# A change to a kernel

A Trainium2 kernel in raw Bass. Each change is traced through the code before it is run; then its result is given, and at the end why.

## The inputs

The reference program's inputs, by name, type and shape:

~~~text
x: float32 [8, 256, 256]
itok_B_6_14: int32 [8]
condB_dt: float32 [8]
L0_cond_ln_g: float32 [256]
L0_cond_ln_b: float32 [256]
L0_cond_subj_emb: float32 [32, 64]
L0_cond_hyp_w1: float32 [64, 128]
L0_cond_hyp_b1: float32 [128]
L0_cond_hyp_w2: float32 [128, 128]
L0_cond_hyp_b2: float32 [128]
L0_cond_sty_w1: float32 [128, 64]
L0_cond_sty_b1: float32 [64]
L0_cond_sty_w2: float32 [64, 512]
L0_cond_sty_b2: float32 [512]
L0_cond_router_w: float32 [256, 8]
L0_cond_exp_w1: float32 [8, 256, 1024]
L0_cond_exp_b1: float32 [8, 1024]
L0_cond_exp_w2: float32 [8, 1024, 256]
L0_cond_exp_b2: float32 [8, 256]
L1_cond_A_grid: float32 [2, 256, 256]
L1_cond_B_grid: float32 [3, 256, 256]
~~~

## The kernel

This version passes the check below. Parts that the changes do not touch are left out, as marked.

~~~python
from contextlib import ExitStack
import numpy as np
import concourse.bass as bass
from concourse import mybir
ALU = mybir.AluOpType
ACT = mybir.ActivationFunctionType
F32 = mybir.dt.float32
F32R = mybir.dt.float32r
BF16 = mybir.dt.bfloat16
I32 = mybir.dt.int32
AX_X = mybir.AxisListType.X
P = 128
NB, T, D = 8, 256, 256
N = NB * T
NJ = N // P
KD = D // P
E, FF, TOPK = 8, 1024, 2
S_SUB, SE, SH = 32, 64, 128
FB = FF // P
ST = 256
TB = ST // P
NS = N * TOPK // ST + E - 1
NC = NS * TB
BANKS = FB // 2
EMPTY = 8192.0
C_IDENT = 0
C_PART = C_IDENT + P
C_BEFORE = C_PART + 2
C_EXPERT = C_BEFORE + P
C_SLOT = C_EXPERT + NJ * E
C_FRONT = C_SLOT + NS * E
C_D1 = C_FRONT
C_D2 = C_D1 + KD * T
C_EDGE = C_D2 + KD * T
C_ALL = C_EDGE + 24
def stencil(n):
    d1, d2 = np.zeros((n, n)), np.zeros((n, n))
    for i in range(1, n - 1):
        d1[i, i - 1], d1[i, i + 1] = -0.5, 0.5
        d2[i, i - 1], d2[i, i], d2[i, i + 1] = 1, -2, 1
    d1[0, :3] = [-1.5, 2, -0.5]
    d1[-1, -3:] = [0.5, -2, 1.5]
    d2[0, :4] = [2, -5, 4, -1]
    d2[-1, -4:] = [-1, 4, -5, 2]
    return d1, d2
def constants():
# ... lines 47 to 50 left out
    c[:, C_EXPERT:C_EXPERT + NJ * E] = np.tile(np.arange(E), NJ)
# ... lines 52 to 63 left out
SMALL = {}
# ... lines 65 to 69 left out
SMALL_ALL = sum(v[1] for v in SMALL.values())
def pack(inputs):
    out = np.zeros((P, SMALL_ALL), np.float32)
    for name, (rows, cols, at) in SMALL.items():
        a = np.asarray(inputs["L0_cond_" + name])
        if name == "router_w":
            a = a.reshape(KD, P, E).transpose(1, 0, 2)
        elif a.ndim == 1 and cols > 1:
            a = a.reshape(cols, P).T
        out[:rows, at:at + cols] = a.reshape(rows, cols)
    return out
def moe_then_stencil(nc, x, ids, dt, exp_w1, exp_b1, exp_w2, exp_b2, a_grid, b_grid, small, consts, out):
    h_rows = nc.dram_tensor("h_rows", (N, D), F32, kind="Internal").ap()
    y_rows = nc.dram_tensor("y_rows", (TOPK * N, D), F32, kind="Internal").ap()
    ctx = ExitStack()
    with ctx:
        def sb(name, shape, dt_=F32):
            return ctx.enter_context(nc.sbuf_tensor(name, shape, dt_))
        def sem(name):
            return ctx.enter_context(nc.semaphore(name))
        psum = ctx.enter_context(nc.psum_tensor("psum", [P, 8, 512], F32))
        banks = [psum[:, i, :] for i in range(8)]
# ... lines 92 to 100 left out
        b2_all = sb("b2_all", [P, E, D])
# ... lines 102 to 106 left out
        edge_w = sb("edge_w", [P, 2, 2 * KD, 8])
        edge_t = sb("edge_t", [P, KD, 8])
        with ExitStack() as phase:
            def own(name, shape, dt_=F32):
                return phase.enter_context(nc.sbuf_tensor(name, shape, dt_))
# ... lines 112 to 124 left out
        with ExitStack() as phase:
            def own(name, shape, dt_=F32):
                return phase.enter_context(nc.sbuf_tensor(name, shape, dt_))
# ... lines 128 to 198 left out
        def part(name):
            rows, cols, at = SMALL[name]
            return small_sb[0:rows, at:at + cols]
# ... lines 202 to 205 left out
        with ExitStack() as phase:
            def own(name, shape, dt_=F32):
                return phase.enter_context(nc.sbuf_tensor(name, shape, dt_))
            Y1, Y2, F0, FV, FD, GG, GF, PA, PB, CC, U1, U2, PP, PQ, SM, OUT = (
                [own(f"{n}_{par}", [P, 4 * D])[:, :] for par in range(2)]
                for n in ("t_y1", "t_y2", "t_f0", "t_f", "t_fd", "t_keep", "t_kept", "t_a0f", "t_b2f", "t_d1b2f",
                          "t_u1", "t_b0f", "t_pf", "t_qf", "t_cols", "t_out"))
            edge_p = own("edge_p", [P, 2, 2, 4, 2, 4])
        x_in = [sem(f"x_in{i}") for i in range(4)]
        ident_in, cst_in = sem("ident_in"), sem("cst_in")
# ... lines 216 to 238 left out
        rank_ok = sem("rank_ok")
        tok_ok = sem("tok_ok")
        ohrow_ok = sem("ohrow_ok")
        perm_mm = sem("perm_mm")
        e_ok = sem("e_ok")
        w1_in = [sem(f"w1_in{i}") for i in range(2)]
        w2_in = [sem(f"w2_in{i}") for i in range(2)]
        w1_hi, w1_lo, w2_hi, w2_lo = sem("w1_hi"), sem("w1_lo"), sem("w2_hi"), sem("w2_lo")
        first_lo = sem("first_lo")
        h_hi, h_lo = sem("h_hi"), sem("h_lo")
        b1_ok = sem("b1_ok")
        l1_done, relu_ok, hid_hi, hid_lo, l2_done = (sem("l1_done"), sem("relu_ok"), sem("hid_hi"),
                                                     sem("hid_lo"), sem("l2_done"))
        pool_go = sem("pool_go")
        tr_done, y_ok = sem("tr_done"), sem("y_ok")
        src_ok, dst_ok = sem("src_ok"), sem("dst_ok")
        rows_in = [sem(f"rows_in{i}") for i in range(2)]
        y_out = [sem(f"y_out{i}") for i in range(2)]
        y_in = [sem(f"y_in{i}") for i in range(2)]
        t_f, t_u2, t_p, t_q = (sem(n) for n in ("t_f", "t_u2", "t_p", "t_q"))
        t_u1, t_s, t_gf, t_mm, t_relu = (sem(n) for n in ("t_u1", "t_s", "t_gf", "t_mm", "t_relu"))
        t_keep, t_fd = sem("t_keep"), sem("t_fd")
        out_dma = [sem(f"out_dma{i}") for i in range(2)]
        grids_ok = sem("grids_ok")
        x_tok = x.rearrange("b (q p) d -> p (b q) d", p=P)
        out_tok = out.rearrange("b (q p) d -> p (b q) d", p=P)
        h_rows_tok = h_rows.rearrange("(j p) d -> p j d", p=P)
        y_rows_tok = y_rows.rearrange("(c j p) d -> c p j d", c=TOPK, p=P)
        w1_of = exp_w1.rearrange("e (k p) f -> p e k f", p=P)
        w2_of = exp_w2.rearrange("e (p b) d -> p e (b d)", b=FB)
        block = ctx.enter_context(nc.Block())
        NPAIR = NB // 2
        LOOP = range(1, (NS - 1) // 2)
        assert NS % 2 == 1
        @block.sync
        def _(sp):
            for i in range(4):
                sp.dma_start(x_sb[:, 4 * i:4 * i + 4, :], x_tok[:, 4 * i:4 * i + 4, :]).then_inc(x_in[i], 16)
            for b in range(NB):
                sp.wait_ge(htok_ok, b + 1)
                for j in range(2 * b, 2 * b + 2):
                    sp.dma_start(h_rows_tok[:, j, :].rearrange("p (k n) -> p k n", k=KD),
                                 h_tok[:, j, :, 0:P]).then_inc(hrows_out, 16)
            def weights(s, par, ring):
                e = sp.value_load(e_idx[0:1, bass.DynSlice(s, 1)], min_val=0, max_val=E - 1)
                if ring:
                    sp.wait_ge(w1_hi, s - 1)
                    sp.wait_ge(w1_lo, s - 1)
                sp.dma_start(w1_raw[par].rearrange("p (k f) -> p k f", k=KD),
                             w1_of[:, bass.DynSlice(e, 1), :, :].rearrange("p e k f -> p (e k) f")
                             ).then_inc(w1_in[par], 16)
                if ring:
                    sp.wait_ge(w2_hi, s - 1)
                    sp.wait_ge(w2_lo, s - 1)
                sp.dma_start(w2_raw[par], w2_of[:, bass.DynSlice(e, 1), :].rearrange("p e n -> p (e n)")
                             ).then_inc(w2_in[par], 16)
            sp.wait_ge(e_ok, 1)
            sp.wait_ge(back_t, NB)
            weights(0, 0, False)
            weights(1, 1, False)
            with sp.Fori(1, LOOP.stop) as m:
                for par in range(2):
                    weights(2 * m + par, par, True)
            weights(NS - 1, 0, True)
            sp.wait_ge(l2_done, NS)
            for par in range(2):
                sp.wait_ge(y_out[par], 32 * ((NS + 1 - par) // 2))
            for g in range(NPAIR):
                if g >= 2:
                    sp.wait_ge(t_f, g - 1)
                for c, buf in enumerate((Y1, Y2)):
                    sp.dma_start(buf[g % 2].rearrange("p (j d) -> p j d", j=4),
                                 y_rows_tok[c, :, 4 * g:4 * g + 4, :]).then_inc(y_in[g % 2], 16)
            for g in range(NPAIR):
                sp.wait_ge(t_relu, g + 1)
                sp.dma_start(out_tok[:, 4 * g:4 * g + 4, :],
                             OUT[g % 2].rearrange("p (j d) -> p j d", j=4)).then_inc(out_dma[g % 2], 16)
            for par in range(2):
                sp.wait_ge(out_dma[par], 16 * (NPAIR // 2))
            sp.wait_ge(hrows_out, 16 * NJ)
        @block.scalar
        def _(act):
            def load(dst, src, s):
                act.dma_start(dst, src).then_inc(s, 16)
            load(id_i[:, :], ids.rearrange("(a b) -> a b", a=1).partition_broadcast(S_SUB), sty_in)
            load(small_sb[:, :], small, sty_in)
            load(cst[:, 0:C_BEFORE], consts[:, 0:C_BEFORE], ident_in)
            load(cst[:, C_BEFORE:C_FRONT], consts[:, C_BEFORE:C_FRONT], cst_in)
            act.wait_ge(sty_in, 32)
            act.wait_ge(sty_pe, 1)
            act.activation(se_t[:, :], banks[1][0:SE, 0:NB], ACT.Copy).then_inc(sty_act, 1)
            act.wait_ge(sty_pe, 2)
            act.activation(hy1[:, :], banks[1][:, 8:8 + NB], ACT.Relu, bias=hb1[:, 0:1]).then_inc(sty_act, 1)
            act.wait_ge(sty_pe, 3)
            act.activation(hy2[:, :], banks[1][:, 16:16 + NB], ACT.Identity, bias=hb2[:, 0:1]).then_inc(sty_act, 1)
            act.wait_ge(sty_pe, 4)
            act.activation(sy1[:, :], banks[1][0:SH // 2, 24:24 + NB], ACT.Relu,
                           bias=sbi1[:, 0:1]).then_inc(sty_act, 1)
            act.wait_ge(sty_pe, 5)
            for c in range(4):
                last = act.activation(sty[:, c, :], banks[1][:, 32 + 8 * c:40 + 8 * c], ACT.Identity,
                                      bias=sbi2[:, c:c + 1])
            last.then_inc(sty_act, 1)
            def front(b):
                act.wait_ge(fwd_t, b + 1)
                for k in range(KD):
                    last = act.activation(h_pre[:, k, T * b:T * b + T], banks[4 + b % 2][:, T * k:T * k + T],
                                          ACT.Identity, bias=ln_offset[:, k:k + 1], scale=ln_gain[:, k:k + 1])
                last.then_inc(pre_ok, 1)
            def styled(b):
                act.wait_ge(aff_ok, b + 1)
                for k in range(KD):
                    last = act.activation(hT[:, k, T * b:T * b + T], h_pre[:, k, T * b:T * b + T], ACT.Identity,
                                          bias=aff_b[:, b, k:k + 1], scale=aff_a[:, b, k:k + 1])
                last.then_inc(ht_ok, 1)
            def rows(b):
                act.wait_ge(back_t, b + 1)
                at = 6 if b % 2 == 0 else 2
                act.activation(h_tok[:, 2 * b:2 * b + 2, :, :],
                               psum[:, at:at + 2, 0:KD * (P + E)].rearrange("p j (k n) -> p j k n", k=KD),
                               ACT.Copy).then_inc(htok_ok, 1)
# ... lines 360 to 381 left out
            act.activation(e2[:, :], gap[:, :], ACT.Exp).then_inc(e2_ok, 1)
            def split_w1(s, par, landed, first=False):
                act.wait_ge(w1_in[par], landed)
                if not first:
                    act.wait_ge(l1_done, BANKS * (s - 1))
                act.activation(w_split[:, 0, par, 0, :].rearrange("p (k b f) -> p k b f", k=KD, b=FB),
                               w1_raw[par].rearrange("p (k f b) -> p k b f", k=KD, b=FB),
                               ACT.Copy).then_inc(w1_hi, 1)
            def split_w2(s, par, landed, first=False):
                act.wait_ge(w2_in[par], landed)
                if not first:
                    act.wait_ge(l2_done, s - 1)
                act.activation(w_split[:, 1, par, 0, :], w2_raw[par], ACT.Copy).then_inc(w2_hi, 1)
            def split_h(s, par, first=False, bank=6):
                act.wait_ge(tr_done, s + 1)
                if not first:
                    act.wait_ge(l1_done, BANKS * (s - 1))
                act.activation(slot_h[:, par, 0, :, :], banks[bank].rearrange("p (k n) -> p k n", k=KD),
                               ACT.Copy).then_inc(h_hi, 1)
            def step(s, par, landed, begin=BANKS, last_slot=False):
                e = act.value_load(e_idx[0:1, bass.DynSlice(s, 1)], min_val=0, max_val=E - 1)
                act.activation(b1_cur[:, par, :],
# ... lines 404 to 408 left out
                for bank in range(BANKS):
                    act.wait_ge(l1_done, BANKS * s + bank + 1)
                    if begin > 0 or bank >= 2:
                        act.wait_ge(hid_lo, BANKS * s + bank - 1)
                    for i in range(2):
                        blk = 2 * bank + i
# ... lines 415 to 431 left out
            def relu_out(g):
                act.wait_ge(t_mm, g + 1)
                if g >= 2:
                    act.wait_ge(out_dma[g % 2], 16 * (g // 2))
                act.activation(OUT[g % 2].rearrange("p (i q d) -> p q i d", i=2, q=2),
                               psum[:, 2 * g:2 * g + 2, :].rearrange("p q (i d) -> p q i d", i=2),
                               ACT.Relu).then_inc(t_relu, 1)
            act.wait_ge(grids_ok, 1)
            act.wait_ge(l2_done, NS)
            act.wait_ge(y_ok, NS)
            def keep(g):
                if g >= 2:
                    act.wait_ge(t_gf, g - 1)
                for i in range(2):
                    last = act.activation(GG[g % 2][:, 512 * i:512 * i + 512],
                                          grid[:, 3, :, :].rearrange("p q d -> p (q d)"), ACT.Identity,
                                          bias=ones8[:, 0:1], scale=dt_n[:, 2 * g + i:2 * g + i + 1])
                last.then_inc(t_keep, 1)
# ... lines 450 to 465 left out
        def _(pool):
            pool.memset(half[:, :], -0.5).then_inc(half_set, 1)
            pool.wait_ge(half_set, 1)
            def number(out, pattern):
                pool.iota(out, pattern=pattern, base=0, channel_multiplier=0,
                          allow_small_or_imprecise_dtypes=True).then_inc(iota_ok, 1)
            for i in range(NB + 3):
                if i < NB:
                    pool.wait_ge(var1_ok, i + 1)
                    pool.tensor_tensor(rs1[:, 2 * i:2 * i + 2], var1[:, 2 * i:2 * i + 2], half[:, 0:2],
                                       ALU.pow).then_inc(rs1_ok, 1)
                if i == 0:
                    number(tile_of[:, :], [[1, TOPK * NJ]])
                    number(col_of[:, :, :], [[1, NC], [0, TOPK * NJ]])
                if i == NB:
                    number(row_of[:, :, :], [[1, P], [0, TOPK * NJ]])
                if i >= 3:
                    pool.wait_ge(var2_ok, i - 2)
                    pool.tensor_tensor(rs2[:, i - 3, :], var2[:, i - 3, :], half[:, 0:KD],
                                       ALU.pow).then_inc(rs2_ok, 1)
            def gather(s, par, ring):
                pool.wait_ge(src_ok, s + 1)
                if ring:
                    pool.wait_ge(tr_done, s - 1)
                pool.sem_inc(pool_go, 1)
                for t in range(TB):
                    pool.indirect_dma_start(
                        out=gathered[:, par, t, :], out_offset=None, in_=h_rows,
                        in_offset=bass.IndirectOffsetOnAxis(ap=src_cur[:, par, t:t + 1], axis=0),
                    ).then_inc(rows_in[par], 16)
            def scatter(s, par):
                pool.wait_ge(y_ok, s + 1)
                pool.wait_ge(dst_ok, s + 1)
                pool.sem_inc(pool_go, 1)
                for t in range(TB):
                    pool.indirect_dma_start(
                        out=y_rows, out_offset=bass.IndirectOffsetOnAxis(ap=dst_cur[:, par, t:t + 1], axis=0),
                        in_=y_sb[:, par, t, :], in_offset=None, bounds_check=TOPK * N - 1, oob_is_err=False,
                    ).then_inc(y_out[par], 16)
            def high(s, par, ring):
                for bank in range(BANKS):
                    pool.wait_ge(relu_ok, BANKS * s + bank + 1)
                    if ring and bank == 0:
                        pool.wait_ge(l2_done, s - 1)
                    pool.sem_inc(pool_go, 1)
                    pool.tensor_scalar(hid[:, par, 0, 2 * bank:2 * bank + 2, :], relu[:, bank % 2, :, :],
                                       1.0, 0.0, ALU.mult, ALU.add).then_inc(hid_hi, 1)
            pool.wait_ge(w1_hi, 1)
            pool.tensor_tensor(w_split[:, 0, 0, 1, :].rearrange("p (k b f) -> p k b f", k=KD, b=FB),
                               w1_raw[0].rearrange("p (k f b) -> p k b f", k=KD, b=FB),
                               w_split[:, 0, 0, 0, :].rearrange("p (k b f) -> p k b f", k=KD, b=FB).bitcast(F32),
                               ALU.subtract).then_inc(first_lo, 1)
            pool.wait_ge(hrows_out, 16 * NJ)
            gather(0, 0, False)
            gather(1, 1, False)
            for s in range(2):
                gather(s + 2, s, True)
                high(s, s, False)
            with pool.Fori(1, LOOP.stop) as m:
                for par in range(2):
                    s = 2 * m + par
                    gather(s + 2, par, True)
                    high(s, par, True)
                    scatter(s - 2, par)
            high(NS - 1, 0, True)
            scatter(NS - 3, 0)
            scatter(NS - 2, 1)
            scatter(NS - 1, 0)
            for g in range(NPAIR):
                par = g % 2
                f = FD[par].rearrange("p (i n) -> p i n", i=2)
                pool.wait_ge(t_f, g + 1)
                pool.wait_ge(t_keep, g + 1)
                if g >= 2:
                    pool.wait_ge(t_mm, g - 1)
                pool.tensor_tensor(GF[par], GG[par], FV[par], ALU.mult).then_inc(t_gf, 1)
                pool.wait_ge(t_fd, g + 1)
                jobs = [(U2, grid[:, 2:3, :, :].rearrange("p a q d -> p a (q d)"), t_u2)]
                if g < NPAIR - 1:
                    jobs += [(PP, gr[:, 0:1, :], t_p), (PQ, gr[:, 1:2, :], t_q)]
                for dst, by, done in jobs:
                    pool.tensor_tensor(dst[par].rearrange("p (i n) -> p i n", i=2), by.broadcast_to([P, 2, 512]), f,
                                       ALU.mult).then_inc(done, 1)
        @block.tensor
        def _(pe):
            pe.wait_ge(sty_in, 32)
            pe.wait_ge(sty_dve, 1)
            pe.matmul(banks[1][0:SE, 0:NB], emb[:, :], oh_s[:, :], start=True, stop=True).then_inc(sty_pe, 1)
            pe.wait_ge(sty_act, 1)
            pe.matmul(banks[1][:, 8:8 + NB], hw1[:, :], se_t[:, :], start=True, stop=True).then_inc(sty_pe, 1)
            pe.wait_ge(sty_act, 2)
            pe.matmul(banks[1][:, 16:16 + NB], hw2[:, :], hy1[:, :], start=True, stop=True).then_inc(sty_pe, 1)
            pe.wait_ge(sty_act, 3)
            pe.matmul(banks[1][0:SH // 2, 24:24 + NB], sw1[:, :], hy2[:, :], start=True, stop=True).then_inc(sty_pe, 1)
            pe.wait_ge(sty_act, 4)
            for c in range(4):
                last = pe.matmul(banks[1][:, 32 + 8 * c:40 + 8 * c], sw2[:, P * c:P * c + P], sy1[:, :],
                                 start=True, stop=True)
            last.then_inc(sty_pe, 1)
            pe.wait_ge(ident_in, 16)
            def forward(b):
                pe.wait_ge(z_ok, b + 1)
                if b >= 2:
                    pe.wait_ge(pre_ok, b - 1)
                for k in range(KD):
                    for q in range(2):
                        last = pe.transpose(banks[4 + b % 2][:, T * k + P * q:T * k + P * q + P],
                                            z[:, (2 * b + q) % 4, P * k:P * k + P], ident)
                last.then_inc(fwd_t, 1)
            def back(b):
                pe.wait_ge(ht_ok, b + 1)
                if b >= 2:
                    pe.wait_ge(htok_ok, b - 1)
                for q in range(2):
                    for k in range(KD):
                        at = (P + E) * k
                        last = pe.matmul(banks[(6 if b % 2 == 0 else 2) + q][:, at:at + P + E],
                                         hT[:, k, T * b + P * q:T * b + P * q + P], eye_rw[:, k, :],
                                         start=True, stop=True)
                last.then_inc(back_t, 1)
# ... lines 586 to 593 left out
            rank = banks[2][:, 0:NJ * E]
            pe.matmul(rank, before_bf[:, :], m_bf[:, :, :].rearrange("p j e -> p (j e)"), start=True, stop=False)
            for d in range(1, NJ):
                pe.matmul(rank[:, E * d:NJ * E], ones_bf[:, :],
                          m_bf[:, 0:NJ - d, :].rearrange("p j e -> p (j e)"), start=False, stop=(d == NJ - 1))
            for j in range(NJ):
                last = pe.matmul(banks[3][:, 0:E], ones_bf[:, :], m_bf[:, j, :], start=(j == 0), stop=(j == NJ - 1))
            last.then_inc(rank_ok, 1)
            pe.wait_ge(tok_ok, 1)
            for t in range(TOPK * NJ):
                if t % NJ == 0:
                    pe.wait_ge(ohrow_ok, t // NJ + 1)
                last = pe.matmul(banks[1][:, 128:128 + 2 * NC], oh_row[:, :, t],
                                 tok[:, :, :, t].rearrange("p a n -> p (a n)"),
                                 start=(t == 0), stop=(t == TOPK * NJ - 1))
            last.then_inc(perm_mm, 1)
            def turn(s, par, mr, first=False, bank=6):
                pe.wait_ge(rows_in[par], mr)
                if not first:
                    pe.wait_ge(h_hi, s)
                    pe.wait_ge(h_lo, s)
                for k in range(KD):
                    for t in range(TB):
                        last = pe.transpose(banks[bank][:, ST * k + P * t:ST * k + P * t + P],
                                            gathered[:, par, t, P * k:P * k + P], ident)
                last.then_inc(tr_done, 1)
            PARTS = ((0, 0), (0, 1), (1, 0))
            def layer1(s, par, first=False):
                pe.wait_ge(w1_hi, s + 1)
                pe.wait_ge(w1_lo, s + 1)
                pe.wait_ge(h_hi, s + 1)
                pe.wait_ge(h_lo, s + 1)
                for blk in range(FB):
                    bank = blk // 2
                    if blk % 2 == 0 and not first:
                        pe.wait_ge(relu_ok, BANKS * s + bank - 3)
                    n = 0
                    for k in range(KD):
                        for w, h in PARTS:
                            at = (k * FB + blk) * P
                            last = pe.matmul(banks[bank][:, ST * (blk % 2):ST * (blk % 2) + ST],
                                             w_split[:, 0, par, w, at:at + P], slot_h[:, par, h, k, :],
                                             start=(n == 0), stop=(n == 3 * KD - 1))
                            n += 1
                    if blk % 2:
                        last.then_inc(l1_done, 1)
            def layer2(s, par, ring):
                pe.wait_ge(w2_hi, s + 1)
                pe.wait_ge(w2_lo, s + 1)
                pe.wait_ge(hid_lo, BANKS * (s + 1))
                if ring:
                    pe.wait_ge(y_ok, s - 1)
                for t in range(TB):
                    n = 0
                    for blk in range(FB):
                        for h, w in PARTS:
                            last = pe.matmul(banks[4 + par][:, D * t:D * t + D],
                                             hid[:, par, h, blk, P * t:P * t + P],
                                             w_split[:, 1, par, w, D * blk:D * blk + D],
                                             start=(n == 0), stop=(n == 3 * FB - 1))
                            n += 1
                last.then_inc(l2_done, 1)
            turn(0, 0, 32, first=True)
            turn(1, 1, 32, first=True, bank=7)
            layer1(0, 0, first=True)
            layer1(1, 1)
            turn(2, 0, 64)
            layer2(0, 0, False)
            layer1(2, 0)
            turn(3, 1, 64)
            layer2(1, 1, False)
            with pe.Fori(1, LOOP.stop) as m:
                layer1(2 * m + 1, 1)
                turn(2 * m + 2, 0, 32 * m + 64)
                layer2(2 * m, 0, True)
                layer1(2 * m + 2, 0)
                turn(2 * m + 3, 1, 32 * m + 64)
                layer2(2 * m + 1, 1, True)
            layer2(NS - 1, 0, True)
            def rows_mm(g, q, w, v, k, start=False, stop=False):
                v = v.rearrange("p (i q d) -> p q i d", i=2, q=2)
                return pe.matmul(banks[2 * g + q].rearrange("p (i d) -> p i d", i=2), w, v[:, k, :, :],
                                 start=start, stop=stop)
            def along_rows(g, col, u):
                for q in range(2):
                    for k in range(2):
                        at = col + T * k + P * q
                        rows_mm(g, q, cst[:, at:at + P], u[g % 2], k)
            for g in range(NPAIR + 1):
                if g >= 1:
                    pe.wait_ge(t_s, g)
                    for q in range(2):
                        last = rows_mm(g - 1, q, ident, SM[(g - 1) % 2], q, stop=True)
                    last.then_inc(t_mm, 1)
                if g < NPAIR:
                    pe.wait_ge(t_gf, g + 1)
                    for q in range(2):
                        rows_mm(g, q, ident, GF[g % 2], q, start=True)
                    pe.wait_ge(t_u2, g + 1)
                    along_rows(g, C_D2, U2)
# ... lines 694 to 696 left out
        def _(dve):
            steps = [0]
            def link(ins):
                steps[0] += 1
                ins.then_inc(chain, 1)
                dve.wait_ge(chain, steps[0])
            link(dve.memset(ones8[:, :], 1.0))
            def front(i):
# ... lines 705 to 739 left out
                if do_tok:
                    dve.tensor_scalar(var1[:, 2 * i:2 * i + 2], mv1[:, 2 * i:2 * i + 2, 1], 1e-5, None,
                                      ALU.add).then_inc(var1_ok, 1)
                if do_chan:
                    dve.tensor_scalar(var2[:, chan, :], mv2[:, chan, :, 1], 1e-8, None, ALU.add).then_inc(var2_ok, 1)
                if do_aff:
                    dve.tensor_tensor(aff_b[:, aff, :], sty[:, KD:2 * KD, aff], aff_m[:, aff, :],
# ... lines 747 to 771 left out
            def spread(v):
                return v.rearrange("p (j a) -> p j a", a=1).broadcast_to([P, NJ, E])
# ... lines 774 to 783 left out
            dve.tensor_tensor(gap[:, :], mx[:, 1, :], mx[:, 0, :], ALU.subtract).then_inc(gap_ok, 1)
            dve.tensor_tensor(m_bf[:, :, :], oh[:, 0, :, :], oh[:, 1, :, :], ALU.add).then_inc(m_ok, 1)
            dve.wait_ge(e2_ok, 1)
            link(dve.tensor_scalar(den[:, :], e2[:, :], 1.0, None, ALU.add))
# ... lines 788 to 798 left out
            link(dve.tensor_reduce(e_sum[:, :], e_cmp[:, :, :], AX_X, ALU.add))
            dve.tensor_scalar(e_idx[:, :], e_sum[:, :], -1.0, None, ALU.add).then_inc(e_ok, 1)
            link(dve.tensor_scalar(base[:, :], t_off[:, :], float(ST), None, ALU.mult))
            link(dve.tensor_tensor(pos[:, :, :], banks[2][:, 0:NJ * E].rearrange("p (j e) -> p j e", e=E),
# ... lines 803 to 812 left out
            TC = TOPK * NJ
            def by_tile(v, n):
                return v.rearrange("p (a t) -> p a t", a=1).broadcast_to([P, n, TC])
            dve.wait_ge(iota_ok, 3)
            link(dve.tensor_tensor(oh_col[:, :, :], by_tile(col_f[:, :], NC), col_of[:, :, :], ALU.is_equal))
            dve.tensor_scalar(tok[:, 0, :, :], oh_col[:, :, :], cst[:, C_PART + 1:C_PART + 2], None, ALU.mult)
            dve.tensor_tensor(tok[:, 1, :, :], oh_col[:, :, :], by_tile(tile_of[:, :], NC),
                              ALU.mult).then_inc(tok_ok, 1)
            for n in range(2):
                at = slice(NJ * n, NJ * n + NJ)
                dve.tensor_tensor(
                    oh_row[:, :, at],
                    low_f[:, at].rearrange("p (a t) -> p a t", a=1).broadcast_to([P, P, NJ]), row_of[:, :, at],
                    ALU.is_equal).then_inc(ohrow_ok, 1)
            dve.wait_ge(perm_mm, 1)
            parts = banks[1][:, 128:128 + 2 * NC]
            link(dve.tensor_copy(num_e[:, :], parts[:, 0:NC]))
            link(dve.scalar_tensor_tensor(out=num[:, :], in0=parts[:, NC:2 * NC], scalar=float(P), in1=num_e[:, :],
                                          op0=ALU.mult, op1=ALU.add))
            link(dve.tensor_scalar(num_f[:, :], num[:, :], 0.0, EMPTY, ALU.is_equal, ALU.mult))
            link(dve.scalar_tensor_tensor(out=dst_i[:, :], in0=num[:, :], scalar=-1.0, in1=num_f[:, :],
                                          op0=ALU.add, op1=ALU.add))
            dve.memset(src_i[:, NC:NC + TB], 0)
            link(dve.tensor_scalar(src_i[:, 0:NC], dst_i[:, :], N - 1, None, ALU.bitwise_and))
            def source(s, par, ring):
                if ring is not None:
                    dve.wait_ge(rows_in[par], ring)
                dve.tensor_copy(src_cur[:, par, :], src_i[:, bass.DynSlice(TB * s, TB)]).then_inc(src_ok, 1)
            def low_w1(s, par):
                dve.wait_ge(w1_hi, s + 1)
                dve.tensor_tensor(w_split[:, 0, par, 1, :].rearrange("p (k b f) -> p (k b) f", k=KD, b=FB)
                                  .rearrange("p (k b) f -> p k b f", k=KD),
                                  w1_raw[par].rearrange("p (k f b) -> p k b f", k=KD, b=FB),
                                  w_split[:, 0, par, 0, :].rearrange("p (k b f) -> p k b f", k=KD, b=FB).bitcast(F32),
                                  ALU.subtract).then_inc(w1_lo, 1)
            def low_w2(s, par):
                dve.wait_ge(w2_hi, s + 1)
                dve.tensor_tensor(w_split[:, 1, par, 1, :], w2_raw[par], w_split[:, 1, par, 0, :].bitcast(F32),
                                  ALU.subtract).then_inc(w2_lo, 1)
            def low_h(s, par, bank=6):
                dve.wait_ge(h_hi, s + 1)
                dve.tensor_tensor(slot_h[:, par, 1, :, :], banks[bank].rearrange("p (k n) -> p k n", k=KD),
                                  slot_h[:, par, 0, :, :].bitcast(F32), ALU.subtract).then_inc(h_lo, 1)
            def low_hid(s, par):
                for bank in range(BANKS):
                    dve.wait_ge(hid_hi, BANKS * s + bank + 1)
                    dve.tensor_tensor(hid[:, par, 1, 2 * bank:2 * bank + 2, :], relu[:, bank % 2, :, :],
                                      hid[:, par, 0, 2 * bank:2 * bank + 2, :].bitcast(F32),
                                      ALU.subtract).then_inc(hid_lo, 1)
            def finish(s, par, ring):
                e = dve.value_load(e_idx[0:1, bass.DynSlice(s, 1)], min_val=0, max_val=E - 1)
                if ring is not None:
                    dve.wait_ge(y_out[par], ring)
                dve.tensor_copy(dst_cur[:, par, :], dst_i[:, bass.DynSlice(TB * s, TB)]).then_inc(dst_ok, 1)
                dve.wait_ge(l2_done, s + 1)
                dve.tensor_tensor(y_sb[:, par, :, :], banks[4 + par].rearrange("p (t d) -> p t d", t=TB),
                                  b2_all[:, bass.DynSlice(e, 1), :].broadcast_to([P, TB, D]),
                                  ALU.add).then_inc(y_ok, 1)
            source(0, 0, None)
            source(1, 1, None)
            low_h(0, 0)
            low_h(1, 1, bank=7)
            dve.wait_ge(first_lo, 1)
            dve.sem_inc(w1_lo, 1)
            dve.wait_ge(exp_in, 32)
            def dve_step(s, par, gathered_by, scattered_by, first=False, turned=False):
                source(s + 2, par, gathered_by)
                if not first:
                    finish(s - 2, par, scattered_by)
                low_w1(s + 1, 1 - par)
                low_hid(s, par)
                if not turned:
                    low_h(s + 1, 1 - par)
                low_w2(s, par)
# ... lines 887 to 892 left out
            A0, A1, B0, B1, B2 = (grid[:, n, :, :].rearrange("p q d -> p (q d)") for n in range(5))
            dve.tensor_scalar(dt_n[:, :], dt_b[:, :], -1.0, None, ALU.mult)
            dve.tensor_tensor(gr[:, 0, :], B1, A1, ALU.subtract)
            dve.tensor_tensor(gr[:, 1, :], B1, A1, ALU.add)
            ew = cst[:, C_EDGE:C_EDGE + 24].rearrange("p (n c) -> p n c", n=3)
            for at, cols in ((slice(0, 4), slice(0, 4)), (slice(4, 8), slice(D - 4, D))):
                for n, gi, dst in ((0, 3, edge_w[:, 0, 0:KD, at]), (1, 1, edge_t[:, :, at]),
                                   (2, 4, edge_w[:, 1, 0:KD, at])):
                    last = dve.tensor_tensor(dst, grid[:, gi, :, cols], ew[:, n:n + 1, at].broadcast_to([P, KD, 4]),
                                             ALU.mult)
            link(last)
            link(dve.tensor_tensor(edge_w[:, 0, 0:KD, :], edge_w[:, 0, 0:KD, :], edge_t[:, :, :], ALU.add))
            dve.tensor_copy(edge_w[:, :, KD:2 * KD, :], edge_w[:, :, 0:KD, :])
            dve.tensor_scalar(gr[:, 2, :], B2, 0.5, None, ALU.mult)
            dve.tensor_scalar(gr[:, 0:2, :], gr[:, 0:2, :], 0.5, None, ALU.mult).then_inc(grids_ok, 1)
            last_round = (NS - 1) // 2
            finish(NS - 3, 0, 32 * (last_round - 1))
            low_hid(NS - 1, 0)
            low_w2(NS - 1, 0)
            finish(NS - 2, 1, 32 * (last_round - 1))
            finish(NS - 1, 0, 32 * last_round)
            dve.wait_ge(grids_ok, 1)
            def edge_cols(v):
                return v[:, :, 0:4], v[:, :, D - 4:D]
            def add_up(g):
                dve.wait_ge(y_in[g % 2], 32 * (g // 2 + 1))
                y1, y2, f, f0 = (v[g % 2].rearrange("p (j d) -> p j d", j=4) for v in (Y1, Y2, FV, F0))
                if g >= 2:
                    dve.wait_ge(t_fd, g - 1)
                    dve.wait_ge(t_gf, g - 1)
                for j in range(4):
                    last = dve.scalar_tensor_tensor(out=f0[:, j, :], in0=y1[:, j, :],
                                                    scalar=gates[:, 0, 4 * g + j:4 * g + j + 1],
                                                    in1=x_sb[:, 4 * g + j, :], op0=ALU.mult, op1=ALU.add)
                link(last)
                for j in range(4):
                    last = dve.scalar_tensor_tensor(out=f[:, j, :], in0=y2[:, j, :],
                                                    scalar=gates[:, 1, 4 * g + j:4 * g + j + 1],
                                                    in1=f0[:, j, :], op0=ALU.mult, op1=ALU.add)
                last.then_inc(t_f, 1)
                dve.wait_ge(t_f, g + 1)
            def wide(v):
                return v.rearrange("p (i n) -> p i n", i=2)
            def over(v):
                return v.rearrange("p (a n) -> p a n", a=1).broadcast_to([P, 2, 512])
            def rows_of(v):
                return v.rearrange("p (r d) -> p r d", d=D)
            def products(g):
                par = g % 2
                f, a, b, u1 = FD[par], PA[par], PB[par], U1[par]
                if g >= 2:
                    dve.wait_ge(t_mm, g - 1)
                dve.wait_ge(t_fd, g + 1)
                dve.tensor_tensor(wide(a), over(A0), wide(f), ALU.mult)
                dve.tensor_tensor(wide(b), over(gr[:, 2, :]), wide(f), ALU.mult)
                for kind in range(2):
                    for side, fe in enumerate(edge_cols(rows_of(f))):
                        last = dve.tensor_tensor(edge_p[:, par, kind, :, side, :], fe,
                                                 edge_w[:, kind, :, 4 * side:4 * side + 4], ALU.mult)
                link(last)
                bv, cv = rows_of(b), rows_of(CC[par])
                dve.tensor_reduce(cv[:, :, 0:D:D - 1], edge_p[:, par, 1, :, :, :], AX_X, ALU.add)
                dve.tensor_reduce(rows_of(SM[par])[:, :, 0:D:D - 1], edge_p[:, par, 0, :, :, :], AX_X, ALU.add)
                link(dve.tensor_tensor(cv[:, :, 1:D - 1], bv[:, :, 2:D], bv[:, :, 0:D - 2], ALU.subtract))
                dve.tensor_tensor(u1, CC[par], a, ALU.subtract).then_inc(t_u1, 1)
            def along_columns(g):
                par = g % 2
                pv, qv = rows_of(PP[par]), rows_of(PQ[par])
                if g == NPAIR - 1:
                    dve.tensor_tensor(wide(PP[par]), over(gr[:, 0, :]), wide(FD[par]), ALU.mult)
                    link(dve.tensor_tensor(wide(PQ[par]), over(gr[:, 1, :]), wide(FD[par]), ALU.mult))
                else:
                    dve.wait_ge(t_p, g + 1)
                    dve.wait_ge(t_q, g + 1)
                dve.tensor_tensor(rows_of(SM[par])[:, :, 1:D - 1], pv[:, :, 2:D], qv[:, :, 0:D - 2],
                                  ALU.add).then_inc(t_s, 1)
            for g in range(NPAIR + 1):
                if g < NPAIR:
# ... lines 971 to 975 left out
_INS = ['x', 'itok_B_6_14', 'condB_dt', 'L0_cond_exp_w1', 'L0_cond_exp_b1', 'L0_cond_exp_w2', 'L0_cond_exp_b2',
        'L1_cond_A_grid', 'L1_cond_B_grid']
def kernel(**inputs):
    import concourse.bacc as _bacc
    from concourse.bass_utils import run_bass_kernel_spmd as _run
    nc = _bacc.Bacc("TRN2", target_bir_lowering=False, num_devices=1)
    arrays, args = {}, []
    given = {name: np.ascontiguousarray(inputs[name]) for name in _INS}
    for name, a in {**given, "small": pack(inputs), "constants": constants()}.items():
        arrays[f"in_{name}_dram"] = a
        args.append(nc.dram_tensor(f"in_{name}_dram", a.shape, mybir.dt.from_np(a.dtype), kind="ExternalInput").ap())
    args.append(nc.dram_tensor("out_0_dram", (NB, T, D), F32, kind="ExternalOutput").ap())
    moe_then_stencil(nc, *args)
    r = _run(nc, [arrays], core_ids=[0])
    return r.results[0]["out_0_dram"]
~~~

## The check

Each version is built for the chip and then run in the instruction-level simulator with its race detector on. The run must end, and the outputs must be finite and agree with the reference within bounds. A version can fail by a data race, a semaphore race, a deadlock, NaN or inf, wrong values, a read of memory that it has not written, or a refusal by the build. The simulator fills memory that was never written with NaN and refuses most reads of bytes that still belong to an earlier tile.

## Change 1, to the kernel above

~~~diff
--- before.py
+++ after.py
@@ -251,10 +251,11 @@
                                                      sem("hid_lo"), sem("l2_done"))
         pool_go = sem("pool_go")
         tr_done, y_ok = sem("tr_done"), sem("y_ok")
+        l2_half, y_half = sem("l2_half"), sem("y_half")
         src_ok, dst_ok = sem("src_ok"), sem("dst_ok")
         rows_in = [sem(f"rows_in{i}") for i in range(2)]
         y_out = [sem(f"y_out{i}") for i in range(2)]
-        y_in = [sem(f"y_in{i}") for i in range(2)]
+        y_in = [[sem(f"y{c}_in{i}") for i in range(2)] for c in range(TOPK)]
         t_f, t_u2, t_p, t_q = (sem(n) for n in ("t_f", "t_u2", "t_p", "t_q"))
         t_u1, t_s, t_gf, t_mm, t_relu = (sem(n) for n in ("t_u1", "t_s", "t_gf", "t_mm", "t_relu"))
         t_keep, t_fd = sem("t_keep"), sem("t_fd")
@@ -308,7 +309,7 @@
                     sp.wait_ge(t_f, g - 1)
                 for c, buf in enumerate((Y1, Y2)):
                     sp.dma_start(buf[g % 2].rearrange("p (j d) -> p j d", j=4),
-                                 y_rows_tok[c, :, 4 * g:4 * g + 4, :]).then_inc(y_in[g % 2], 16)
+                                 y_rows_tok[c, :, 4 * g:4 * g + 4, :]).then_inc(y_in[c][g % 2], 16)
             for g in range(NPAIR):
                 sp.wait_ge(t_relu, g + 1)
                 sp.dma_start(out_tok[:, 4 * g:4 * g + 4, :],
@@ -493,11 +494,13 @@
                         out=gathered[:, par, t, :], out_offset=None, in_=h_rows,
                         in_offset=bass.IndirectOffsetOnAxis(ap=src_cur[:, par, t:t + 1], axis=0),
                     ).then_inc(rows_in[par], 16)
-            def scatter(s, par):
-                pool.wait_ge(y_ok, s + 1)
+            def scatter(s, par, halves=False):
+                pool.wait_ge(y_half if halves else y_ok, 1 if halves else s + 1)
                 pool.wait_ge(dst_ok, s + 1)
                 pool.sem_inc(pool_go, 1)
                 for t in range(TB):
+                    if halves and t == 1:
+                        pool.wait_ge(y_ok, s + 1)
                     pool.indirect_dma_start(
                         out=y_rows, out_offset=bass.IndirectOffsetOnAxis(ap=dst_cur[:, par, t:t + 1], axis=0),
                         in_=y_sb[:, par, t, :], in_offset=None, bounds_check=TOPK * N - 1, oob_is_err=False,
@@ -530,7 +533,7 @@
             high(NS - 1, 0, True)
             scatter(NS - 3, 0)
             scatter(NS - 2, 1)
-            scatter(NS - 1, 0)
+            scatter(NS - 1, 0, halves=True)
             for g in range(NPAIR):
                 par = g % 2
                 f = FD[par].rearrange("p (i n) -> p i n", i=2)
@@ -637,21 +640,27 @@
                             n += 1
                     if blk % 2:
                         last.then_inc(l1_done, 1)
-            def layer2(s, par, ring):
+            def layer2(s, par, ring, halves=False):
                 pe.wait_ge(w2_hi, s + 1)
                 pe.wait_ge(w2_lo, s + 1)
                 pe.wait_ge(hid_lo, BANKS * (s + 1))
                 if ring:
                     pe.wait_ge(y_ok, s - 1)
                 for t in range(TB):
+                    bank = 4 + par
+                    if halves and t == 1:
+                        pe.wait_ge(y_ok, s)
+                        bank = 5 - par
                     n = 0
                     for blk in range(FB):
                         for h, w in PARTS:
-                            last = pe.matmul(banks[4 + par][:, D * t:D * t + D],
+                            last = pe.matmul(banks[bank][:, D * t:D * t + D],
                                              hid[:, par, h, blk, P * t:P * t + P],
                                              w_split[:, 1, par, w, D * blk:D * blk + D],
                                              start=(n == 0), stop=(n == 3 * FB - 1))
                             n += 1
+                    if halves and t == 0:
+                        last.then_inc(l2_half, 1)
                 last.then_inc(l2_done, 1)
             turn(0, 0, 32, first=True)
             turn(1, 1, 32, first=True, bank=7)
@@ -669,7 +678,7 @@
                 layer1(2 * m + 2, 0)
                 turn(2 * m + 3, 1, 32 * m + 64)
                 layer2(2 * m + 1, 1, True)
-            layer2(NS - 1, 0, True)
+            layer2(NS - 1, 0, True, halves=True)
             def rows_mm(g, q, w, v, k, start=False, stop=False):
                 v = v.rearrange("p (i q d) -> p q i d", i=2, q=2)
                 return pe.matmul(banks[2 * g + q].rearrange("p (i d) -> p i d", i=2), w, v[:, k, :, :],
@@ -859,14 +868,22 @@
                     dve.tensor_tensor(hid[:, par, 1, 2 * bank:2 * bank + 2, :], relu[:, bank % 2, :, :],
                                       hid[:, par, 0, 2 * bank:2 * bank + 2, :].bitcast(F32),
                                       ALU.subtract).then_inc(hid_lo, 1)
-            def finish(s, par, ring):
+            def finish(s, par, ring, halves=False):
                 e = dve.value_load(e_idx[0:1, bass.DynSlice(s, 1)], min_val=0, max_val=E - 1)
                 if ring is not None:
                     dve.wait_ge(y_out[par], ring)
                 dve.tensor_copy(dst_cur[:, par, :], dst_i[:, bass.DynSlice(TB * s, TB)]).then_inc(dst_ok, 1)
+                y = banks[4 + par].rearrange("p (t d) -> p t d", t=TB)
+                if halves:
+                    dve.wait_ge(l2_half, 1)
+                    dve.tensor_tensor(y_sb[:, par, 0:1, :], y[:, 0:1, :], b2_all[:, bass.DynSlice(e, 1), :],
+                                      ALU.add).then_inc(y_half, 1)
+                    y, t0 = banks[5 - par].rearrange("p (t d) -> p t d", t=TB)[:, 1:TB, :], 1
+                else:
+                    t0 = 0
                 dve.wait_ge(l2_done, s + 1)
-                dve.tensor_tensor(y_sb[:, par, :, :], banks[4 + par].rearrange("p (t d) -> p t d", t=TB),
-                                  b2_all[:, bass.DynSlice(e, 1), :].broadcast_to([P, TB, D]),
+                dve.tensor_tensor(y_sb[:, par, t0:TB, :], y,
+                                  b2_all[:, bass.DynSlice(e, 1), :].broadcast_to([P, TB - t0, D]),
                                   ALU.add).then_inc(y_ok, 1)
             source(0, 0, None)
             source(1, 1, None)
@@ -910,12 +927,13 @@
             low_hid(NS - 1, 0)
             low_w2(NS - 1, 0)
             finish(NS - 2, 1, 32 * (last_round - 1))
-            finish(NS - 1, 0, 32 * last_round)
+            finish(NS - 1, 0, 32 * last_round, halves=True)
             dve.wait_ge(grids_ok, 1)
             def edge_cols(v):
-                return v[:, :, 0:4], v[:, :, D - 4:D]
+                ends = v.rearrange("p r (s c) -> p r s c", c=4)
+                return ends[:, :, 0:D // 4:D // 4 - 1, :]
             def add_up(g):
-                dve.wait_ge(y_in[g % 2], 32 * (g // 2 + 1))
+                dve.wait_ge(y_in[0][g % 2], 16 * (g // 2 + 1))
                 y1, y2, f, f0 = (v[g % 2].rearrange("p (j d) -> p j d", j=4) for v in (Y1, Y2, FV, F0))
                 if g >= 2:
                     dve.wait_ge(t_fd, g - 1)
@@ -925,6 +943,7 @@
                                                     scalar=gates[:, 0, 4 * g + j:4 * g + j + 1],
                                                     in1=x_sb[:, 4 * g + j, :], op0=ALU.mult, op1=ALU.add)
                 link(last)
+                dve.wait_ge(y_in[1][g % 2], 16 * (g // 2 + 1))
                 for j in range(4):
                     last = dve.scalar_tensor_tensor(out=f[:, j, :], in0=y2[:, j, :],
                                                     scalar=gates[:, 1, 4 * g + j:4 * g + j + 1],
@@ -946,9 +965,8 @@
                 dve.tensor_tensor(wide(a), over(A0), wide(f), ALU.mult)
                 dve.tensor_tensor(wide(b), over(gr[:, 2, :]), wide(f), ALU.mult)
                 for kind in range(2):
-                    for side, fe in enumerate(edge_cols(rows_of(f))):
-                        last = dve.tensor_tensor(edge_p[:, par, kind, :, side, :], fe,
-                                                 edge_w[:, kind, :, 4 * side:4 * side + 4], ALU.mult)
+                    last = dve.tensor_tensor(edge_p[:, par, kind, :, :, :], edge_cols(rows_of(f)),
+                                             edge_w[:, kind, :, :].rearrange("p r (s c) -> p r s c", s=2), ALU.mult)
                 link(last)
                 bv, cv = rows_of(b), rows_of(CC[par])
                 dve.tensor_reduce(cv[:, :, 0:D:D - 1], edge_p[:, par, 1, :, :, :], AX_X, ALU.add)
~~~

### Trace

1. Hunks in order.
- Semaphores: `l2_half` and `y_half` are new, and `y_in` becomes `y_in[c][par]` (four names).
- SP: each `Y1`/`Y2` load increments its own `y_in[c][g % 2]`.
- Pool: `scatter(..., halves)` waits `y_half` first and `y_ok` before t=1. It is used for slot NS-1.
- PE: `layer2(..., halves)` puts t=1 in bank `5 - par`, with a wait `y_ok >= s` and an increment of `l2_half` after t=0.
- DVE: `finish(..., halves)` does two adds, from bank 4 columns 0:256 and bank 5 columns 256:512.
- DVE: `edge_cols` returns one 4-D view, `add_up` has split waits, and `products` has one multiply per kind.

2. Constants: NS = 2048*2/256 + 7 = 23, so the last slot is 22 with par 0. `LOOP.stop` = 11, so m runs 1..10 and slots 2..21 go through the loops. `last_round` = 11.

3. PE at the end. Trip m=10 issues layer1(21), turn(22), layer2(20), layer1(22), turn(23), layer2(21). Then layer2(22, 0, True, halves=True) waits `y_ok >= 21`. Slots 0..20 have then left PSUM, so bank 4 (last read by finish(20)) is free.
- t=0 writes bank 4 columns 0:256 with 24 matmuls, the last of which increments `l2_half` to 1.
- t=1 waits `y_ok >= 22`, which finish(21) gives after reading bank 5. It then writes bank 5 columns 256:512.
- `last.then_inc(l2_done, 1)` sits on the last t=1 matmul, a different instruction from the one carrying `l2_half`. The count reaches 23.

4. Can PE and DVE meet in a bank? The first-half add reads bank 4 while PE writes only bank 5. finish(21) reads bank 5 while PE writes bank 4. The second add waits `l2_done >= 23`. The PSUM page makes a collision a matter of bank and quadrant, and no pair shares a bank here. A `start=True` clears bits over a whole bank, but each bank holds a single group of this slot and slot 21 is already evacuated, so no partial sum is lost.

5. Does the new wait close a cycle? PE t=1 needs finish(21). DVE order is finish(20), low_hid(22), low_w2(22), finish(21), finish(22).
- finish(21) needs `y_out[1] >= 320`: odd scatters 1..19 are ten, and scatter(19) is in Pool's trip s=21. It also needs `l2_done >= 22`, from layer2(21), issued before the halved layer.
- low_hid(22) needs Pool's high(22), which follows the loop and precedes scatter(20). Its inputs are relu from ACT and layer1(22), and none waits on the second half.
- finish(22) needs `y_out[0] >= 352`: even scatters 0..20 are eleven, and scatter(20) needs `y_ok >= 21` and `dst_ok >= 21`, both from finish(20).
The chain runs forward only.

6. scatter(22). `y_half >= 1` has one producer and one increment. `dst_ok >= 23` covers the `dst_cur` copy made in finish(22). The t=0 DMA reads `y_sb[:, 0, 0, :]`, written by the first add. Concurrently DVE writes `y_sb[:, 0, 1:2, :]`, the next 1024 bytes per partition, so the two are disjoint. The t=1 DMA is issued after `pool.wait_ge(y_ok, s + 1)` = 23, which only the second add supplies. Is the missing second `pool_go` a loss? No printed wait names that semaphore, and the wait itself precedes the DMA on the Pool queue. Each DMA adds 16 to `y_out[0]`: 12 slots give 384, equal to SP's `32 * ((23 + 1) // 2)`.

7. Overwriting `y_sb` and `dst_cur` for slot 22: finish(22) waits `y_out[0] >= 352`, the full count of all earlier even scatters, so both DMAs of slot 20 have landed.

8. Shapes in finish. The first add has out [128,1,256], in0 `y[:, 0:1, :]` [128,1,256] and in1 `b2_all` at DynSlice(e,1), [128,1,256]. The second has `y_sb[:, 0, 1:2, :]`, bank 5 view `[:, 1:2, :]` and a broadcast to [128,1,256]. The unhalved path keeps t0=0 and y of two tiles, as before. One PSUM input and fp32 throughout are legal for VectorE.

9. Later users of banks 4 and 5: `rows_mm` for g=2 writes them after `t_gf >= 3`. That follows `t_f`, hence the y loads, hence `y_out` in full, hence both adds. ACT's wait `y_ok >= 23` comes only from the second add, and the first precedes it on the in-order DVE.

10. The split y semaphores. For g=0, DVE waits `y_in[0][0] >= 16`, computes f0 from Y1, links, waits `y_in[1][0] >= 16`, then reads Y2. For g=2 the values are 32 and 32, and for g=3 (par 1) also 32. Can g=2's load fill g=0's count? SP waits `t_f >= g - 1` = 1 before it, and `t_f` increments only after both waits of g=0 passed. One DMA per semaphore is in flight, as the DMA page asks. Reuse of Y1 by g=2 is covered by the same `t_f`.
F0 is now written before Y2 has landed. If F0 overlays an older phase's buffer, the Y1 load still follows SP's waits on `l2_done` and both `y_out`, so that ordering is intact.

11. Edge view. `rows_of(FD[par])` is [128,4,256]. Splitting with c=4 gives [128,4,64,4]. The slice 0:64:63 picks s=0 and 63, namely columns 0..3 and 252..255, matching the old pair. Output `edge_p[:, par, kind]` is [128,4,2,4]. `edge_w[:, kind]` [128,4,8] splits into [128,4,2,4], with side 0 at 0:4 and side 1 at 4:8.
Is the operand legal? Free steps are 256, 252 and 1: three free dimensions, and the DVE operand page names three 3-D patterns for this layout. low_w1 also uses three free dimensions, with w1_raw's k, b, f not mergeable.
`link(last)` now hangs on the kind=1 multiply, still the last one issued. The reduces after it read both kinds, and kind 0 is one instruction earlier in the same in-order queue.

12. Left out: the DVE driver loop at 971 to 975 and parts of step. Whether they name `edge_cols` or `y_in` cannot be seen, and no printed line suggests it. The total semaphore count cannot be formed; four more are added.

13. Weighing: no fault was found. The riskiest new access is PE's t=1 write into bank 5 beside DVE's read of slot 21, closed by `pe.wait_ge(y_ok, s)` with s=22. Next is the early t=0 scatter, closed by `y_half` and the disjoint half of `y_sb`. The forecast is that the version passes, with remaining doubt on the unprinted lines and the builder's handling of the strided edge view.

Verdict before the run: it passes the check (chance of passing: 87 in 100).

### Result

The version passed the check.

## Why change 1 passed

A near version failed with a data race:

~~~text
PsumBankConflict: PSUM bank conflict (core 0): DVE READ(psum) and the earlier PE WRITE(psum) both use PSUM bank 4, partitions 0-31, and nothing orders them: the earlier instruction is PE instruction #2436 and engine DVE is only synchronized with PE instructions through #2416.
Prior Instruction I-1658 :  PE Matmult out=[dt.float32@psum_set+2304:[[4096, 128], [1, 256]]] in=[dt.float32r@w_split_set+11776:[[16384, 128], [1, 256]], dt.float32r@hid_set+1664:[[8192, 128], [1, 128]]] start_tensor_calc=False stop_tensor_calc=False tile_size=(128, 128) tile_position=(0, 0) 
[cut]
~~~

From that version to this one:

~~~diff
--- before.py
+++ after.py
@@ -648,8 +648,12 @@
                     pe.wait_ge(y_ok, s - 1)
                 for t in range(TB):
+                    bank = 4 + par
+                    if halves and t == 1:
+                        pe.wait_ge(y_ok, s)
+                        bank = 5 - par
                     n = 0
                     for blk in range(FB):
                         for h, w in PARTS:
-                            last = pe.matmul(banks[4 + par][:, D * t:D * t + D],
+                            last = pe.matmul(banks[bank][:, D * t:D * t + D],
                                              hid[:, par, h, blk, P * t:P * t + P],
                                              w_split[:, 1, par, w, D * blk:D * blk + D],
@@ -875,5 +879,5 @@
                     dve.tensor_tensor(y_sb[:, par, 0:1, :], y[:, 0:1, :], b2_all[:, bass.DynSlice(e, 1), :],
                                       ALU.add).then_inc(y_half, 1)
-                    y, t0 = y[:, 1:TB, :], 1
+                    y, t0 = banks[5 - par].rearrange("p (t d) -> p t d", t=TB)[:, 1:TB, :], 1
                 else:
                     t0 = 0
~~~

The easiest place to break is the last slot, where DVE adds the first half of the output while PE already computes the second. In the near version both halves went to `banks[4 + par]`, bank 4. Its message names a PE write at `psum_set+2304`, which is 4*512 + 256: bank 4, column 256, the second half. The DVE read is cut off, and is likely the `y[:, 0:1, :]` add after `l2_half`. DVE was synchronized only through PE #2416, and the write is #2436. Disjoint columns did not help. The rule comes from the message and the PSUM page alike: two engines must be ordered per bank and quadrant, not per address.

Here `bank = 5 - par` sends t=1 to bank 5, and the second add reads `banks[5 - par]`. Bank 5 still held slot 21, so `pe.wait_ge(y_ok, s)`, with s = 22, makes PE wait for finish(21). DVE issues finish(21) before finish(22), and finish(21) itself waits for `l2_done` 22, from layer2(21), and for `y_out[1]` at 320, from the odd scatters up to slot 19; neither depends on the second half, so the wait closes no cycle. The second add waits for `l2_done` 23. A version with bank 5 but without that wait was not run.

The trace in hindsight. The forecast was right. Steps 3 and 4 decided it: bank 4 for t=0, bank 5 for t=1, `y_ok` at 22 before the switch; step 5 showed that the wait closes. Recounted: NS = 23, 24 matmuls per half, `y_out` at 320, 352 and 384, `y_in` at 16 and 32, edge steps 256, 252 and 1. Step 12 left open the omitted lines 971 to 975 and the semaphore total, and step 13 the builder's handling of the strided edge view; the pass settles these for the build and simulator, not for a chip.

To carry over. When an evacuation is split so that a read of one half overlaps matmuls into the other, check that the halves lie in different PSUM banks, and that the borrowed bank's last reader is waited for without closing a cycle.
